# Perceiver block: latent-cache cross-attention, self-attention and a gated feed-forward

A Trainium2 kernel in raw Bass, and a series of changes to it. Each change is traced through the code, then its result is given.

The kernel runs as a sequence of blocks; `cross_attention` goes through 16 tiles of four batches ("quarters"), each tile in 16 steps of one 128-row score chunk. In a step the tensor engine scores two chunks ahead and turns the previous chunk's weights, the vector engine finds the peak and normalises, and the scalar engine exponentiates and copies turned weights to SBUF. Every fourth step `mix` sums one quarter's values into one of the two banks of `mix_ps`; the scalar engine then rounds that bank into `mixed[0]` and the vector engine stores the remainder in `mixed[1]`. `project` multiplies a whole tile's two parts by the output weights during the next tile, and `add_out` adds the result to `x1`. Counting semaphores such as `mix_done`, `mix_rounded`, `mix_stored` and `out_done` order the engines, while the dictionaries `rounds`, `stores` and `shares` say at which step each engine issues its part.

## The inputs

The reference program's inputs, by name, type and shape:

~~~text
x: float32 [64, 32, 512]
ctx_512: float32 [64, 257, 128]
L0_xattn_Wq: float32 [2048, 512]
L0_xattn_w_kc_q: float32 [16, 128, 384]
L0_xattn_w_kc_kv: float32 [16, 128, 128]
L0_xattn_W_qr: float32 [16, 384, 64]
L0_xattn_W_kr: float32 [16, 128, 64]
L0_xattn_Wo: float32 [512, 2048]
L0_attn_basis_q: float32 [64, 512]
L0_attn_phase_q: float32 [512, 64]
L0_attn_amp_q: float32 [512, 64]
L0_attn_basis_k: float32 [64, 512]
L0_attn_phase_k: float32 [512, 64]
L0_attn_amp_k: float32 [512, 64]
L0_attn_basis_v: float32 [64, 512]
L0_attn_phase_v: float32 [512, 64]
L0_attn_amp_v: float32 [512, 64]
L0_attn_basis_o: float32 [64, 512]
L0_attn_phase_o: float32 [512, 64]
L0_attn_amp_o: float32 [512, 64]
L0_ffn_amp_w: float32 [512, 512]
L0_ffn_amp_b: float32 [512]
L0_ffn_ph_w: float32 [512, 512]
L0_ffn_ph_b: float32 [512]
L0_ffn_ent_w: float32 [2, 512, 2048]
L0_ffn_ent_b: float32 [2, 2048]
L0_ffn_ent_pw: float32 [2, 2048, 512]
L0_ffn_ent_pb: float32 [2, 512]
L0_ffn_path_w: float32 [2, 2, 512, 512]
L0_ffn_path_b: float32 [2, 2, 512]
L0_ffn_phase: float32 [2, 2, 512]
L0_ffn_ln3_g: float32 [2, 512]
L0_ffn_ln3_b: float32 [2, 512]
L0_ffn_ln4_g: float32 [2, 512]
L0_ffn_ln4_b: float32 [2, 512]
~~~

## The kernel

This version passes the check below. Parts that the changes do not touch are left out, as marked.

~~~python
from contextlib import ExitStack
import numpy as np
import concourse.bass as bass
from concourse import mybir
ALU = mybir.AluOpType
ACT = mybir.ActivationFunctionType
F32 = mybir.dt.float32
F32R = mybir.dt.float32r
AX_X = mybir.AxisListType.X
P = 128
B, S, D = 64, 32, 512
L, DC = 257, 128
H, K = 16, 128
DQ, R = 384, 64
HARM, HD = 64, 32
FE = 2048
TILES = B * S // P
BT = P // S
CD, CQ, CF = D // P, DQ // P, FE // P
SG = 8
NSG = S // SG
HG = 4
EPS = 1e-5
PI = float(np.pi)
W_Q, W_KCQ, W_QR, W_QR2, W_KR, W_KV, W_O, W_ALL = np.cumsum([0, D, DQ, CQ * R, CQ * R, P, P, D]).tolist()
def wait(engine, sem, value):
    if isinstance(value, int) and value <= 0:
        return
    engine.wait_ge(sem, value)
def repeat(engine, count, body):
    body(0)
    with engine.Fori(1, count) as i:
        body(i)
# ... lines 34 to 37 left out
def low_part(nc, low, value, high):
    return nc.vector.tensor_tensor(low, value, high.bitcast(F32), ALU.subtract)
class Chain:
    def __init__(self, engine, sem, per_turn=0):
        self.engine, self.sem, self.per_turn, self.base, self.n = engine, sem, per_turn, 0, 0
# ... lines 43 to 50 left out
def normalise_input(nc, x, x_t, ident, eps):
    with ExitStack() as ctx:
        sb = lambda n, s: ctx.enter_context(nc.sbuf_tensor(n, s, F32))
        sem = lambda n: ctx.enter_context(nc.semaphore(n))
# ... lines 55 to 59 left out
        flipped = ctx.enter_context(nc.psum_tensor("a_flipped", [P, 2, D], F32))
# ... lines 61 to 66 left out
        def _(sp):
            def body(i):
                for u in range(4):
                    wait(sp, normed, 4 * i + u - 3)
                    sp.dma_start(xin[:, u], x_tiles[bass.ds(4 * i + u, 1)].rearrange("t p d -> p (t d)")).then_inc(x_loaded[u], 16)
            repeat(sp, TILES // 4, body)
        @block.vector
        def _(dve):
            chain = Chain(dve, chained, 5)
            def body(i):
                chain.turn(i)
                for u in range(4):
                    dve.wait_ge(x_loaded[u], 16 * (i + 1))
                    chain(nc.vector.tensor_reduce(total[:, u:u + 1], xin[:, u], AX_X, ALU.add))
                nc.vector.tensor_scalar(neg_mean[:], total[:], -1.0 / D, None, ALU.mult).then_inc(centred, 1)
                dve.wait_ge(rooted, i + 1)
                chain(nc.vector.reciprocal(rstd[:], deviation[:]))
                for u in range(4):
                    wait(dve, turned, 4 * i + u - 3)
                    nc.vector.tensor_scalar(xn[:, u], xin[:, u], neg_mean[:, u:u + 1], rstd[:, u:u + 1], ALU.add,
                                            ALU.mult).then_inc(normed, 1)
                dve.wait_ge(normed, 4 * i + 4)
            repeat(dve, TILES // 4, body)
        @block.tensor
        def _(pe):
            def body(i):
                for u in range(4):
                    pe.wait_ge(normed, 4 * i + u + 1)
                    wait(pe, stored, 4 * i + u - 1)
                    for c in range(CD):
                        last = nc.tensor.transpose(flipped[:, u % 2, c * P:(c + 1) * P], xn[:, u, c * P:(c + 1) * P], ident[:])
                    last.then_inc(turned, 1)
            repeat(pe, TILES // 4, body)
        @block.scalar
        def _(act):
            def body(i):
                act.wait_ge(centred, i + 1)
                for u in range(4):
                    wait(act, squared, 4 * i + u)
                    nc.scalar.activation(scratch[:], xin[:, u], ACT.Square, bias=neg_mean[:, u:u + 1],
                                         accum_out=squares[:, u:u + 1]).then_inc(squared, 1)
                act.wait_ge(squared, 4 * i + 4)
                nc.scalar.activation(deviation[:], squares[:], ACT.Sqrt, bias=eps[:], scale=1.0 / D).then_inc(rooted, 1)
                for u in range(4):
                    act.wait_ge(turned, 4 * i + u + 1)
                    nc.scalar.activation(
                        x_t[:, :, :, bass.ds((4 * i + u) * BT, BT)].rearrange("p c s b -> p c b s"),
                        flipped[:, u % 2].rearrange("p (c b s) -> p c b s", c=CD, b=BT), ACT.Copy).then_inc(stored, 1)
            repeat(act, TILES // 4, body)
def query_path(nc, packed, rope_q, x_t, w_vo_dram, q_dram):
    with ExitStack() as ctx:
        sb = lambda n, s: ctx.enter_context(nc.sbuf_tensor(n, s, F32))
        sem = lambda n: ctx.enter_context(nc.semaphore(n))
# ... lines 120 to 128 left out
        ps = ctx.enter_context(nc.psum_tensor("b_ps", [P, 8, D], F32))
# ... lines 130 to 138 left out
        STEPS = HG * NSG
        TURNS = H // HG
        LAST = TURNS * STEPS
# ... lines 142 to 144 left out
        def a_count(i, hh, g):
            return (NSG + 1) * (HG * i + hh) + g + 1
        @block.sync
        def _(sp):
            def load(i, hh):
                wait(sp, qc_done, NSG * (HG * (i - 1) + hh + 1))
                sp.dma_start(w[:, hh], packed[bass.ds(HG * i + hh, 1)].rearrange("h p n -> p (h n)")).then_inc(w_loaded[hh], 16)
# ... lines 152 to 155 left out
            def store_weights(i, hh):
                sp.wait_ge(a_stored, a_count(i, hh, NSG))
                sp.dma_start(w_vo_dram[:, bass.ds(HG * i + hh, 1)].rearrange("p h n -> p (h n)"), w_vo[:, hh % 2]).then_inc(w_vo_out[hh % 2], 16)
# ... lines 159 to 182 left out
            def body(i):
                for hh, g, m in turn_steps:
                    n = STEPS * i + m
                    if g == 0:
                        pool.wait_ge(w_loaded[hh], 16 * (i + 1))
                    wait(pool, rot_ready, n - 1)
                    rotated(nc.gpsimd, sin_part[:, m % 2], hh, g, W_QR2, 1).then_inc(sin_ready, 1)
# ... lines 190 to 202 left out
            def body(i):
                first = isinstance(i, int)
                for hh, g, m in turn_steps:
                    n = STEPS * i + m
                    if g == 0:
                        dve.wait_ge(w_loaded[hh], 16 * (i + 1))
                    wait(dve, m_done, n - 1)
                    rotated(nc.vector, rot[:, m % 2], hh, g, W_QR, 0).then_inc(cos_ready, 1)
                    if m or not first:
                        store_m(n - 1, (m - 1) % 2)
                    dve.wait_ge(sin_ready, n + 1)
                    dve.wait_ge(cos_ready, n + 1)
                    nc.vector.tensor_tensor(rot[:, m % 2], rot[:, m % 2], sin_part[:, m % 2], ALU.add).then_inc(rot_ready, 1)
                    if m >= 3 or not first:
                        if (m - 3) % (STEPS // 2) == 0 and not (first and m == 3):
                            wait(dve, staged_out[(m - 3) // (STEPS // 2)], 16 * i)
                        store_qc(n - 3, m - 3)
# ... lines 220 to 260 left out
            def body(i):
                first = isinstance(i, int)
                for hh, g, m in turn_steps:
                    n = STEPS * i + m
                    project_query(i, hh, g)
                    product_m(n, m, hh)
                    if g == NSG - 1:
                        output_weight(i, hh)
                    if m >= 2 or not first:
                        carry_query(n - 2, m - 2)
                    if m >= 1 or not first:
                        reduce_query(n - 1, m - 1, i)
# ... lines 273 to 277 left out
        def _(act):
            def store_qr(n, m):
                act.wait_ge(qr_done, n + 1)
                wait(act, qc_done, n - 1)
                nc.scalar.activation(qr_sb[:, m % 2], ps[0:R, 4 + m % 2], ACT.Copy).then_inc(qr_stored, 1)
            def body(i):
                first = isinstance(i, int)
                for hh, g, m in turn_steps:
                    n = STEPS * i + m
                    act.wait_ge(a_done, a_count(i, hh, g))
                    wait(act, qr_done, n - 1)
                    nc.scalar.activation(q_sb[:, m % 2], ps[:, (hh + g) % 2], ACT.Copy).then_inc(a_stored, 1)
                    if g == NSG - 1:
                        act.wait_ge(a_done, a_count(i, hh, NSG))
                        if hh >= 2 or not first:
                            act.wait_ge(w_vo_out[hh % 2], 16 * (2 * i + hh // 2))
                        nc.scalar.activation(w_vo[:, hh % 2], ps[:, (hh + NSG) % 2], ACT.Copy).then_inc(a_stored, 1)
                    if m >= 1 or not first:
                        store_qr(n - 1, m - 1)
            repeat(act, TURNS, body)
            store_qr(LAST - 1, STEPS - 1)
def cross_attention(nc, cache_t, rope_kv, x, q_dram, w_vo_dram, x1, stat, ident):
    with ExitStack() as ctx:
        sb = lambda n, s, dtype=F32: ctx.enter_context(nc.sbuf_tensor(n, s, dtype))
        pair = lambda n, s: [sb(f"{n}_{part}", s, F32R) for part in ("high", "low")]
        sem = lambda n: ctx.enter_context(nc.semaphore(n))
        CH = H // HG
        STEPS = BT * CH
        table = sb("c_table", [P, 2, L])
        raw = sb("c_raw", [P, BT, L])
        swapped = sb("c_swapped", [P, BT, L])
        part = sb("c_part", [P, 2, L])
        kv_t = sb("c_kv_t", [P, BT, L])
        kv = sb("c_kv", [P, BT, 2, P])
        kv_end = sb("c_kv_end", [1, BT, P])
        q = sb("c_q", [P, BT, H * S])
        peak = sb("c_peak", [P, 4])
        total = sb("c_total", [P, 4])
        inverse = sb("c_inverse", [P, 4])
        e = sb("c_e", [P, 4, L])
        e_t = sb("c_e_t", [P, 2, 2, H * S])
        e_t_end = sb("c_e_t_end", [1, 2, H * S])
        mixed = pair("c_mixed", [P, H, BT, S])
        w_vo = pair("c_w_vo", [P, H, D])
        w_vo_raw = sb("c_w_vo_raw", [P, 4, D])
        scratch = sb("c_scratch", [P, D])
        row_sum, neg_mean, squares = (sb(f"c_{n}", [P, 1]) for n in ("row_sum", "neg_mean", "squares"))
        sc_ps = ctx.enter_context(nc.psum_tensor("c_sc_ps", [P, 2, D], F32))
        et_ps = ctx.enter_context(nc.psum_tensor("c_et_ps", [P, 2, D], F32))
        mix_ps = ctx.enter_context(nc.psum_tensor("c_mix_ps", [P, 2, D], F32))
        out_ps = ctx.enter_context(nc.psum_tensor("c_out_ps", [P, D], F32))
        kv_ps = ctx.enter_context(nc.psum_tensor("c_kv_ps", [P, D], F32))
        table_loaded, x_loaded = sem("c_table_loaded"), sem("c_x_loaded")
        q_loaded = [sem(f"c_q_loaded{u}") for u in range(BT)]
        raw_loaded = [sem(f"c_raw_loaded{u}") for u in range(BT)]
        rotated_, kv_turned, kv_stored, pool_chained = sem("c_rotated"), sem("c_kv_turned"), sem("c_kv_stored"), sem("c_pool_chained")
        scored, peaked, exped, normed = sem("c_scored"), sem("c_peaked"), sem("c_exped"), sem("c_normed")
        turned, et_stored, mix_done, mix_stored = sem("c_turned"), sem("c_et_stored"), sem("c_mix_done"), sem("c_mix_stored")
        out_done, out_free, dve_chained = sem("c_out_done"), sem("c_out_free"), sem("c_dve_chained")
        w_vo_loaded, w_vo_rounded, w_vo_split, mix_rounded = (
            sem(f"c_{n}") for n in ("w_vo_loaded", "w_vo_rounded", "w_vo_split", "mix_rounded"))
        centred, squared, kept = sem("c_centred"), sem("c_squared"), sem("c_kept")
        CHUNKS = B * CH
        block = ctx.enter_context(nc.Block())
        q_in = q_dram.rearrange("b d h s -> b d (h s)")
        @block.sync
        def _(sp):
            sp.dma_start(table[:], rope_kv).then_inc(table_loaded, 16)
            def body(i):
                for u in range(BT):
                    b = BT * i + u
                    if isinstance(i, int):
                        wait(sp, w_vo_split, u)
                        sp.dma_start(w_vo_raw[:], w_vo_dram[:, 4 * u:4 * u + 4]).then_inc(w_vo_loaded, 16)
                    wait(sp, rotated_, b - BT + 1)
                    at = bass.ds(b, 1)
                    sp.dma_start(raw[:, u], cache_t[at].rearrange("b d l -> d (b l)")).then_inc(raw_loaded[u], 16)
                    half = DC // 2
                    for lo, hi in ((0, half), (half, 0)):
                        sp.dma_start(swapped[lo:lo + half, u], cache_t[at, hi:hi + half].rearrange("b d l -> d (b l)")).then_inc(raw_loaded[u], 16)
                    wait(sp, scored, CH * (b - BT + 1))
                    sp.dma_start(q[:, u], q_in[at].rearrange("b d x -> d (b x)")).then_inc(q_loaded[u], 16)
                    if isinstance(i, int) and u == 0:
                        sp.dma_start(x1[:], x.rearrange("(t p) d -> p t d", p=P)).then_inc(x_loaded, 16)
            repeat(sp, TILES, body)
        @block.gpsimd
        def _(pool):
            pool.wait_ge(table_loaded, 16)
            def body(i):
                for u in range(BT):
                    b = BT * i + u
                    pool.wait_ge(raw_loaded[u], 48 * (i + 1))
                    nc.gpsimd.tensor_tensor(part[:, 0], raw[:, u], table[:, 0], ALU.mult).then_inc(pool_chained, 1)
                    nc.gpsimd.tensor_tensor(part[:, 1], swapped[:, u], table[:, 1], ALU.mult).then_inc(pool_chained, 1)
                    pool.wait_ge(pool_chained, 2 * b + 2)
                    wait(pool, scored, CH * (b - BT + 1))
                    wait(pool, kv_turned, b - BT + 1)
                    nc.gpsimd.tensor_tensor(kv_t[:, u], part[:, 0], part[:, 1], ALU.add).then_inc(rotated_, 1)
                    pool.wait_ge(rotated_, b + 1)
            repeat(pool, TILES, body)
        @block.vector
        def _(dve):
            def find_peak(n, j):
                dve.wait_ge(scored, n + 1)
                wait(dve, exped, n - 3)
                nc.vector.tensor_reduce(peak[:, j % 4:j % 4 + 1], sc_ps[:, j % 2, 0:L], AX_X, ALU.max,
                                        negate=True).then_inc(peaked, 1)
            def normalise(n, j):
                k = j % 4
                dve.wait_ge(exped, n + 1)
                nc.vector.reciprocal(inverse[:, k:k + 1], total[:, k:k + 1]).then_inc(dve_chained, 1)
                dve.wait_ge(dve_chained, n + 1)
                nc.vector.tensor_scalar(e[:, k], e[:, k], inverse[:, k:k + 1], None, ALU.mult).then_inc(normed, 1)
            def store_mixed(t, u):
                dve.wait_ge(mix_rounded, BT * t + u + 1)
                low_part(nc, mixed[1][:, :, u], mix_ps[:, u % 2].rearrange("p (h s) -> p h s", h=H), mixed[0][:, :, u]).then_inc(mix_stored, 1)
            def add_out(t):
                dve.wait_ge(out_done, t + 1)
                row = x1[:, bass.ds(t, 1)].rearrange("p t d -> p (t d)")
                nc.vector.scalar_tensor_tensor(row, out_ps[:], 1.0, row, ALU.mult, ALU.add, accum_out=row_sum[:]).then_inc(out_free, 1)
                dve.wait_ge(out_free, t + 2)
                nc.vector.tensor_scalar(neg_mean[:], row_sum[:], -1.0 / D, None, ALU.mult).then_inc(centred, 1)
            def keep_moments(t):
                dve.wait_ge(squared, t + 1)
                nc.vector.tensor_copy(stat[:, 0, bass.ds(t, 1)], neg_mean[:])
                nc.vector.tensor_copy(stat[:, 1, bass.ds(t, 1)], squares[:]).then_inc(kept, 1)
            def body(i):
                first = isinstance(i, int)
                for j in range(STEPS):
                    n = STEPS * i + j
                    find_peak(n, j)
                    if j or not first:
                        normalise(n - 1, j - 1)
                    if j in stores:
                        back, u = stores[j]
                        if not (first and back):
                            store_mixed(i - back, u)
                    if j == 13 and not first:
                        add_out(i - 1)
                    if j == 15 and not first:
                        keep_moments(i - 1)
            stores = {13: (0, 0), 14: (0, 1), 2: (1, 2), 6: (1, 3)}
            dve.wait_ge(x_loaded, 16)
            dve.sem_inc(out_free, 1)
            dve.sem_inc(kept, 1)
            for k in range(H // 4):
                dve.wait_ge(w_vo_rounded, k + 1)
                low_part(nc, w_vo[1][:, 4 * k:4 * k + 4], w_vo_raw[:], w_vo[0][:, 4 * k:4 * k + 4]).then_inc(w_vo_split, 1)
            repeat(dve, TILES, body)
            normalise(CHUNKS - 1, STEPS - 1)
            store_mixed(TILES - 1, BT - 2)
            store_mixed(TILES - 1, BT - 1)
            add_out(TILES - 1)
            keep_moments(TILES - 1)
        @block.scalar
        def _(act):
            def exponential(n, j):
                k = j % 4
                act.wait_ge(peaked, n + 1)
                wait(act, turned, n - 3)
                nc.scalar.activation(e[:, k], sc_ps[:, j % 2, 0:L], ACT.Exp, bias=peak[:, k:k + 1],
                                     accum_out=total[:, k:k + 1]).then_inc(exped, 1)
            def store_turned(n, b, j):
                u, c = (j // CH) % 2, j % CH
                act.wait_ge(turned, n + 1)
                if c == 0:
                    wait(act, mix_done, b - 1)
                nc.scalar.activation(e_t[:, u, :, c * P:(c + 1) * P], et_ps[:, j % 2, 0:2 * P].rearrange("p (k x) -> p k x", k=2), ACT.Copy)
                nc.scalar.activation(e_t_end[:, u, c * P:(c + 1) * P], et_ps[0:1, j % 2, 2 * P:3 * P], ACT.Copy).then_inc(et_stored, 1)
            def square_row(t):
                act.wait_ge(centred, t + 1)
                act.wait_ge(kept, t + 1)
                row = x1[:, bass.ds(t, 1)].rearrange("p t d -> p (t d)")
                nc.scalar.activation(scratch[:], row, ACT.Square, bias=neg_mean[:], accum_out=squares[:]).then_inc(squared, 1)
            def store_kv(b, u):
                act.wait_ge(kv_turned, b + 1)
                wait(act, mix_done, b - BT + 1)
                nc.scalar.activation(kv[:, u], kv_ps[:, 0:2 * P].rearrange("p (k x) -> p k x", k=2), ACT.Copy)
                nc.scalar.activation(kv_end[:, u], kv_ps[0:1, 2 * P:3 * P], ACT.Copy).then_inc(kv_stored, 1)
            def round_mixed(t, u):
                act.wait_ge(mix_done, BT * t + u + 1)
                if u == 0:
                    wait(act, out_done, t)
                nc.scalar.activation(mixed[0][:, :, u], mix_ps[:, u % 2].rearrange("p (h s) -> p h s", h=H), ACT.Copy).then_inc(mix_rounded, 1)
            for k in range(H // 4):
                act.wait_ge(w_vo_loaded, 16 * (k + 1))
                nc.scalar.activation(w_vo[0][:, 4 * k:4 * k + 4], w_vo_raw[:], ACT.Copy).then_inc(w_vo_rounded, 1)
            def body(i):
                first = isinstance(i, int)
                for j in range(STEPS):
                    n, u = STEPS * i + j, j // CH
                    exponential(n, j)
                    if j >= 2 or not first:
                        store_turned(n - 2, BT * i + (j - 2) // CH, (j - 2) % STEPS)
                    if j % CH == 1:
                        store_kv(BT * i + u, u)
                    if j in rounds:
                        back, u = rounds[j]
                        if not (first and back):
                            round_mixed(i - back, u)
                    if j == 14 and not first:
                        square_row(i - 1)
            rounds = {12: (0, 0), 13: (0, 1), 2: (1, 2), 6: (1, 3)}
            repeat(act, TILES, body)
            store_turned(CHUNKS - 2, B - 1, STEPS - 2)
            store_turned(CHUNKS - 1, B - 1, STEPS - 1)
            round_mixed(TILES - 1, BT - 2)
            round_mixed(TILES - 1, BT - 1)
            square_row(TILES - 1)
        @block.tensor
        def _(pe):
            def score(n, b, t, j):
                u, c = j // CH, j % CH
                if c == 0:
                    pe.wait_ge(q_loaded[u], 16 * (t + 1))
                    pe.wait_ge(rotated_, b + 1)
                wait(pe, exped, n - 1)
                nc.tensor.matmul(sc_ps[:, j % 2, 0:L], q[:, u, c * P:(c + 1) * P], kv_t[:, u],
                                 start=True, stop=True).then_inc(scored, 1)
            def turn_kv(b, u):
                pe.wait_ge(rotated_, b + 1)
                wait(pe, kv_stored, b)
                for k in range(2):
                    nc.tensor.transpose(kv_ps[:, k * P:(k + 1) * P], kv_t[:, u, k * P:(k + 1) * P], ident[:])
                nc.tensor.transpose(kv_ps[0:1, 2 * P:3 * P], kv_t[:, u, 2 * P:L], ident[:]).then_inc(kv_turned, 1)
            def turn_weights(n, j):
                pe.wait_ge(normed, n + 1)
                wait(pe, et_stored, n - 1)
                for k in range(2):
                    nc.tensor.transpose(et_ps[:, j % 2, k * P:(k + 1) * P], e[:, j % 4, k * P:(k + 1) * P], ident[:])
                nc.tensor.transpose(et_ps[0:1, j % 2, 2 * P:3 * P], e[:, j % 4, 2 * P:L], ident[:]).then_inc(turned, 1)
            def mix(b, u):
                pe.wait_ge(et_stored, CH * (b + 1))
                pe.wait_ge(kv_stored, b + 1)
                wait(pe, mix_stored, b - 1)
                out = mix_ps[:, u % 2]
                for k in range(2):
                    nc.tensor.matmul(out, kv[:, u, k], e_t[:, u % 2, k], start=k == 0, stop=False)
                nc.tensor.matmul(out, kv_end[:, u], e_t_end[:, u % 2], start=False, stop=True).then_inc(mix_done, 1)
            def project(t, heads):
                if heads[0] == 0:
                    pe.wait_ge(w_vo_split, H // 4)
                    pe.wait_ge(mix_stored, BT * (t + 1))
                    pe.wait_ge(out_free, t + 1)
                for h in heads:
                    last = multiply_parts(nc, out_ps[:], [a[:, h].rearrange("p b s -> p (b s)") for a in mixed],
                                          [w[:, h] for w in w_vo], h == 0, h == H - 1)
                if heads[-1] == H - 1:
                    last.then_inc(out_done, 1)
            shares = {7: range(0, 4), 8: range(4, 8), 9: range(8, 12), 11: range(12, H)}
            def body(i, first=False, final=False):
                for j in range(STEPS):
                    n, u = STEPS * i + j, j // CH
                    if not (final and j >= STEPS - 2):
                        ahead = (j + 2) % STEPS
                        t = i + (j + 2) // STEPS
                        score(n + 2, BT * t + ahead // CH, t, ahead)
                    if j % CH == 0:
                        turn_kv(BT * i + u, u)
                    if j in shares and not first:
                        project(i - 1, shares[j])
                    if j % CH == 2 and (j > CH or not first):
                        mix(BT * i + u - 1, (u - 1) % BT)
                    if j or not first:
                        turn_weights(n - 1, (j - 1) % STEPS)
            score(0, 0, 0, 0)
            score(1, 0, 0, 1)
            body(0, first=True)
            with pe.Fori(1, TILES - 1) as i:
                body(i)
            body(TILES - 1, final=True)
            turn_weights(CHUNKS - 1, STEPS - 1)
            mix(B - 1, BT - 1)
            project(TILES - 1, range(H))
def root_deviations(nc, stat, eps, name):
    with nc.semaphore(f"{name}_rooted") as rooted, nc.semaphore(f"{name}_inverted") as inverted, nc.Block() as block:
        @block.scalar
        def _(act):
            nc.scalar.activation(stat[:, 1], stat[:, 1], ACT.Sqrt, bias=eps[:], scale=1.0 / D).then_inc(rooted, 1)
        @block.vector
        def _(dve):
            dve.wait_ge(rooted, 1)
            nc.vector.reciprocal(stat[:, 1], stat[:, 1]).then_inc(inverted, 1)
            dve.wait_ge(inverted, 1)
MAGIC = 1.5 * 2.0 ** 23
TURN_HI = 6.28125
TURN_LO = 2 * PI - TURN_HI
def head_of(hh):
    chunk, k = divmod(hh, HG)
    return 8 * (chunk // 2) + 2 * k + chunk % 2
def holo_weights(nc, amp_nat, phase_nat, basis_t, basis_o, amp_o, phase_o, half_pi, basis, score_w, value_w, out_w):
    with ExitStack() as ctx:
        sb = lambda n, s: ctx.enter_context(nc.sbuf_tensor(n, s, F32))
        sem = lambda n: ctx.enter_context(nc.semaphore(n))
        NAT, OUT = CD * 3 * HARM, D
        amp = sb("h_amp", [P, NAT + OUT])
        phase = sb("h_phase", [P, NAT + OUT])
        turns = sb("h_turns", [P, NAT + OUT])
        bo = sb("h_bo", [P, CD, HARM])
        ps = ctx.enter_context(nc.psum_tensor("h_ps", [P, 8, 512], F32))
        loaded, cleared, stepped, cosined, weighed, multiplied, kept = (
            sem(f"h_{n}") for n in ("loaded", "cleared", "stepped", "cosined", "weighed", "multiplied", "kept"))
        block = ctx.enter_context(nc.Block())
        @block.sync
        def _(sp):
            sp.dma_start(phase[:, 0:NAT], phase_nat.rearrange("p t i -> p (t i)")).then_inc(loaded, 16)
            sp.wait_ge(cleared, 1)
            sp.dma_start(phase[0:HARM, NAT:], phase_o).then_inc(loaded, 16)
            sp.dma_start(amp[:, 0:NAT], amp_nat.rearrange("p t i -> p (t i)")).then_inc(loaded, 16)
            sp.wait_ge(cleared, 2)
            sp.dma_start(amp[0:HARM, NAT:], amp_o).then_inc(loaded, 16)
            sp.dma_start(bo[:], basis_o).then_inc(loaded, 16)
            sp.dma_start(basis[:], basis_t).then_inc(loaded, 16)
            sp.wait_ge(loaded, 96)
        @block.vector
        def _(dve):
            nc.vector.memset(phase[:, NAT:], 0.0).then_inc(cleared, 1)
            nc.vector.memset(amp[:, NAT:], 0.0).then_inc(cleared, 1)
            dve.wait_ge(loaded, 96)
            dve.wait_ge(cleared, 2)
            steps = (
                lambda: nc.vector.tensor_scalar(turns[:], phase[:], 1.0 / (2 * PI), MAGIC, ALU.mult, ALU.add),
                lambda: nc.vector.tensor_scalar(turns[:], turns[:], MAGIC, None, ALU.subtract),
                lambda: nc.vector.scalar_tensor_tensor(phase[:], turns[:], -TURN_HI, phase[:], ALU.mult, ALU.add),
                lambda: nc.vector.scalar_tensor_tensor(phase[:], turns[:], -TURN_LO, phase[:], ALU.mult, ALU.add),
            )
            for n, step in enumerate(steps):
                step().then_inc(stepped, 1)
                dve.wait_ge(stepped, n + 1)
            dve.wait_ge(cosined, 2)
            nc.vector.tensor_tensor(amp[:], amp[:], phase[:], ALU.mult).then_inc(weighed, 1)
            dve.wait_ge(weighed, 1)
            nc.vector.tensor_copy(out_w[:], amp[0:HARM, NAT:])
            dve.wait_ge(multiplied, 1)
            nc.vector.tensor_scalar(score_w[:].rearrange("p (t r) j -> p r t j", r=4),
                                    ps[0:HARM, 0:4, 0:4 * HARM].rearrange("p r (t j) -> p r t j", t=4),
                                    float(np.float32(1.0) / np.sqrt(np.float32(HD))), None, ALU.mult).then_inc(kept, 1)
            dve.wait_ge(kept, 1)
        @block.scalar
        def _(act):
            act.wait_ge(stepped, 4)
            nc.scalar.activation(phase[:], phase[:], ACT.Abs).then_inc(cosined, 1)
            act.wait_ge(cosined, 1)
            nc.scalar.activation(phase[:], phase[:], ACT.Sin, bias=half_pi[:], scale=-1.0).then_inc(cosined, 1)
            act.wait_ge(multiplied, 2)
            places = value_w[HARM:2 * HARM].rearrange("p (c cp k kp) j -> p c cp k kp j", c=2, cp=2, k=2)
            for r in range(4):
                for c in range(2):
                    nc.scalar.activation(places[:, c, r % 2, :, r // 2],
                                         ps[HARM:2 * HARM, 4 + r, c * 2 * HARM:(c + 1) * 2 * HARM].rearrange("p (k j) -> p k j", k=2), ACT.Copy)
        @block.tensor
        def _(pe):
            pe.wait_ge(weighed, 1)
            weights = amp[:, 0:NAT].rearrange("p (t w i) -> p t w i", t=CD, w=3)
            def rows(h):
                return slice(h % 4 * HD, h % 4 * HD + HD), h // 4
            for h in range(16):
                at, t = rows(h)
                last = nc.tensor.matmul(ps[0:HARM, h % 4, t * HARM:(t + 1) * HARM], weights[at, t, 0], weights[at, t, 1],
                                        start=True, stop=True)
            last.then_inc(multiplied, 1)
            for hh in range(16):
                h, c, k = head_of(hh), hh // 8, hh % 4 // 2
                at, t = rows(h)
                last = nc.tensor.matmul(ps[HARM:2 * HARM, 4 + h % 4, (2 * c + k) * HARM:(2 * c + k + 1) * HARM], weights[at, t, 2], bo[at, t],
                                        start=True, stop=True)
            last.then_inc(multiplied, 1)
def self_attention(nc, x1, stat, basis, score_w, value_w, out_w, ident):
    with ExitStack() as ctx:
        sb = lambda n, s: ctx.enter_context(nc.sbuf_tensor(n, s, F32))
        sem = lambda n: ctx.enter_context(nc.semaphore(n))
        HH = 16
        xn = sb("d_xn", [P, 2, D])
        xn_t = sb("d_xn_t", [P, CD, P])
        reduced = sb("d_reduced", [P, 2, 2, P])
        u_sb = sb("d_u", [P, 2, BT, HG, S])
        shifted = sb("d_shifted", [P, 2, HH, S])
        e = sb("d_e", [P, 2, HH, S])
        peak, total, inverse = (sb(f"d_{n}", [P, 2, HH]) for n in ("peak", "total", "inverse"))
        e_t = sb("d_e_t", [P, HH, P])
        z_sb = sb("d_z", [P, HH, HARM])
        ro_sb = sb("d_ro", [HARM, P])
        scratch = sb("d_scratch", [P, D])
        row_sum, neg_mean, squares = (sb(f"d_{n}", [P, 1]) for n in ("row_sum", "neg_mean", "squares"))
        ps = ctx.enter_context(nc.psum_tensor("d_ps", [P, 8, D], F32))
        T_BANK, R_BANK, U_BANK, S_BANK, P_BANK, Z_BANK = 0, 1, 2, 4, 5, 6
        fetched, normed, turned, turned_out = sem("d_fetched"), sem("d_normed"), sem("d_turned"), sem("d_turned_out")
        reduced_done, reduced_out = sem("d_reduced_done"), sem("d_reduced_out")
        u_done, u_out_a, u_out_d = sem("d_u_done"), sem("d_u_out_a"), sem("d_u_out_d")
        scored, peaked, shifted_out, exped, summed, inverted, weighed = (
            sem(f"d_{n}") for n in ("scored", "peaked", "shifted_out", "exped", "summed", "inverted", "weighed"))
# ... lines 669 to 673 left out
        TURNS = TILES // 2
        block = ctx.enter_context(nc.Block())
        def row_of(t):
            return x1[:, bass.ds(t, 1)].rearrange("p t d -> p (t d)")
# ... lines 678 to 686 left out
            def body(i):
                for v in range(2):
                    t = 2 * i + v
                    wait(pool, turned, t - 1)
                    nc.gpsimd.tensor_tensor(xn[:, v], row_of(t), stat[:, 0, bass.ds(t, 1)].to_broadcast([P, D]), ALU.add).then_inc(fetched, 1)
                    pool.wait_ge(fetched, t + 1)
                    nc.gpsimd.tensor_tensor(xn[:, v], xn[:, v], stat[:, 1, bass.ds(t, 1)].to_broadcast([P, D]), ALU.mult).then_inc(normed, 1)
            repeat(pool, TURNS, body)
        @block.tensor
        def _(pe):
# ... lines 697 to 755 left out
            def project(t):
                pe.wait_ge(ro_out, t + 1)
                nc.tensor.matmul(ps[:, P_BANK], ro_sb[:], out_w[:], start=True, stop=True).then_inc(out_done, 1)
# ... lines 759 to 777 left out
            with pe.Fori(1, TURNS) as i:
                step(2 * i, 0)
                step(2 * i + 1, 1)
            step(TILES, 0, last=True)
        @block.vector
        def _(dve):
# ... lines 784 to 822 left out
            with dve.Fori(1, TURNS) as i:
                step(2 * i, 0)
                step(2 * i + 1, 1)
            step(TILES, 0, last=True)
        @block.scalar
        def _(act):
# ... lines 829 to 861 left out
            with act.Fori(1, TURNS) as i:
                step(2 * i, 0)
                step(2 * i + 1, 1)
            step(TILES, 0, last=True)
def fold_weights(nc, ent_in, ent_out, path, columns, rows, half_pi, ident, folded, bias, out_norm):
    LAYERS, PW, QUARTERS = 2, 2, 4
    PB, PH = LAYERS, LAYERS + LAYERS * PW
    with ExitStack() as ctx:
        sb = lambda n, s: ctx.enter_context(nc.sbuf_tensor(n, s, F32))
        sem = lambda n: ctx.enter_context(nc.semaphore(n))
        NR = LAYERS + 2 * LAYERS * PW + 2
# ... lines 873 to 881 left out
        ps = ctx.enter_context(nc.psum_tensor("f_ps", [P, CD, D], F32))
        bias_ps = ctx.enter_context(nc.psum_tensor("f_bias_ps", [P, D], F32))
# ... lines 884 to 889 left out
        KQ = CF // QUARTERS
        GAIN, OFFSET, ENT_B = 0, 4 * CD, 8 * CD
        MODS = slice(PH, PH + LAYERS * PW)
# ... lines 893 to 1014 left out
def feed_forward(nc, x2, stat, gate_w, gate_b, folded, bias, out_norm, eps, half_pi, ident, out):
    with ExitStack() as ctx:
        sb = lambda n, s, dtype=F32: ctx.enter_context(nc.sbuf_tensor(n, s, dtype))
        pair = lambda n, s: [sb(f"{n}_{part}", s, F32R) for part in ("high", "low")]
        sem = lambda n: ctx.enter_context(nc.semaphore(n))
        G, STEPS = 4, 4
        UNITS, TURNS = G * STEPS, TILES // G
        T = G * P
# ... lines 1023 to 1033 left out
        turn_ps = ctx.enter_context(nc.psum_tensor("e_turn_ps", [P, 2, D], F32))
        mm_ps = ctx.enter_context(nc.psum_tensor("e_mm_ps", [P, 4, D], F32))
# ... lines 1036 to 1046 left out
        MM = UNITS - G
        def row_of(t):
            return x2[:, bass.ds(t, 1)].rearrange("p t d -> p (t d)")
# ... lines 1050 to 1054 left out
            def body(i):
                sp.wait_ge(summed, G * (i + 1))
                sp.dma_start(out_tiles[bass.ds(i, 1)].rearrange("i p u d -> p (i u) d"), y[:]).then_inc(stored, 16)
# ... lines 1058 to 1062 left out
            def body(i):
                for u in range(G):
                    t = G * i + u
                    wait(pool, x_turned, t - G + 1)
                    nc.gpsimd.tensor_tensor(xn[:, u], row_of(t), stat[:, 0, bass.ds(t, 1)].to_broadcast([P, D]), ALU.add).then_inc(fetched, 1)
                    pool.wait_ge(fetched, t + 1)
                    nc.gpsimd.tensor_tensor(xn[:, u], xn[:, u], stat[:, 1, bass.ds(t, 1)].to_broadcast([P, D]), ALU.mult).then_inc(normed, 1)
                for u in range(G):
                    t = G * i + u
                    done = 2 * t
                    pool.wait_ge(y_normed, UNITS * i + MM + u + 1)
                    nc.gpsimd.tensor_tensor(y[:, u], y[:, u], out_norm[:, 0], ALU.mult).then_inc(gained, 1)
                    pool.wait_ge(gained, done + 1)
                    nc.gpsimd.tensor_tensor(y[:, u], y[:, u], out_norm[:, 1], ALU.add).then_inc(gained, 1)
            repeat(pool, TURNS, body)
        RING = 2 * CD + UNITS
# ... lines 1079 to 1125 left out
            def body(i):
                for u in range(G):
                    turn_input(G * i + u, u)
                pe.wait_ge(x_split, G * (i + 1))
                for r in range(2 * CD):
                    gate(i, r)
                for q in range(UNITS):
                    multiply(i, q)
                    if 2 <= q < MM + 2:
                        turn_y(i, q - 2)
# ... lines 1136 to 1177 left out
            def store_turned(i, q):
                j, u = divmod(q, G)
                act.wait_ge(y_turned, MM * i + q + 1)
                act.wait_ge(multiplied, UNITS * i + q + 1)
                nc.scalar.activation(h_t[0][:, :, u * P:(u + 1) * P], turn_ps[:, q % 2].rearrange("p (c x) -> p c x", c=CD), ACT.Copy).then_inc(y_out, 1)
# ... lines 1183 to 1211 left out
            def body(i):
                for u in range(G):
                    at = slice(u * P, (u + 1) * P)
                    dve.wait_ge(x_turned_out, G * i + u + 1)
                    low_part(nc, xn_t[1][:, :, at], turn_ps[:, u % 2].rearrange("p (c x) -> p c x", c=CD), xn_t[0][:, :, at]).then_inc(x_split, 1)
                dve.wait_ge(sined, i + 1)
                for f in range(CD):
                    dve.wait_ge(sigmad, CD * i + f + 1)
                    nc.vector.scalar_tensor_tensor(angle[:, f], angle[:, f], float(np.sqrt(2.0)), sigma[:, f], ALU.mult, ALU.mult).then_inc(h_ready, 1)
                for f in range(CD):
                    dve.wait_ge(h_rounded, CD * i + f + 1)
                    low_part(nc, h_t[1][:, f], angle[:, f], h_t[0][:, f]).then_inc(h_split, 1)
                for q in range(UNITS):
                    if 3 <= q < MM + 3:
                        split_turned(i, q - 3)
                    take(i, q)
                    if q:
                        normalise(i, q - 1)
                normalise(i, UNITS - 1)
                for u in range(G):
                    dve.wait_ge(gained, 2 * (G * i + u + 1))
                    nc.vector.scalar_tensor_tensor(y[:, u], y[:, u], 1.0, row_of(G * i + u), ALU.mult, ALU.add).then_inc(summed, 1)
            repeat(dve, TURNS, body)
def perceiver_block(nc, x, cache_t, packed, rope_q, rope_kv, amp_nat, phase_nat, basis_t, basis_o, amp_o, phase_o,
                    ent_in, ent_out, path, columns, rows, gate_w, gate_b, out):
    q_dram = nc.dram_tensor("carried_queries", (B, DC, H, S), F32, kind="Internal").ap()
    w_vo_dram = nc.dram_tensor("output_weights", (P, H, D), F32, kind="Internal").ap()
    with ExitStack() as ctx:
        sb = lambda n, s: ctx.enter_context(nc.sbuf_tensor(n, s, F32))
        ident = sb("ident", [P, P])
        stat = sb("stat", [P, 2, TILES])
        eps = sb("eps", [P, 1])
        half_pi = sb("half_pi", [P, 1])
        ready = ctx.enter_context(nc.semaphore("ident_ready"))
# ... lines 1246 to 1255 left out
        with nc.sbuf_tensor("x_t", [P, CD, S, B], F32) as x_t:
            normalise_input(nc, x, x_t, ident, eps)
            query_path(nc, packed, rope_q, x_t, w_vo_dram, q_dram)
        x1 = sb("x1", [P, TILES, D])
        cross_attention(nc, cache_t, rope_kv, x, q_dram, w_vo_dram, x1, stat, ident)
        root_deviations(nc, stat, eps, "x1")
        with ExitStack() as scope:
            basis, score_w, value_w, out_w = (scope.enter_context(nc.sbuf_tensor(n, shape, F32)) for n, shape in (
# ... lines 1264 to 1267 left out
        folded = [ctx.enter_context(nc.sbuf_tensor(f"folded_{part}", [P, 4, CD, D], F32R)) for part in ("high", "low")]
# ... lines 1269 to 1277 left out
def kernel(**inputs):
# ... lines 1279 to 1321 left out
    args = [nc.dram_tensor(name, a.shape, mybir.dt.from_np(a.dtype), kind="ExternalInput").ap() for name, a in arrays.items()]
    out = nc.dram_tensor("out", (B * S, D), F32, kind="ExternalOutput").ap()
# ... lines 1324 to 1327 left out
~~~

## The check

Each version is built for the chip and then run in the instruction-level simulator with its race detector on. The run must end, and the outputs must be finite and agree with the reference within bounds. A version can fail by a data race (a PSUM bank conflict among them), a semaphore race, a deadlock, NaN or inf, wrong values, a read of memory that it has not written, or a refusal by the build. The simulator fills memory that was never written with NaN and refuses most reads of bytes that still belong to an earlier tile.

## Change 1, to the kernel above

This one passes the check and is taken as given; a later change starts from it.

~~~diff
--- before.py
+++ after.py
@@ -416,7 +416,7 @@
                         add_out(i - 1)
                     if j == 15 and not first:
                         keep_moments(i - 1)
-            stores = {13: (0, 0), 14: (0, 1), 2: (1, 2), 6: (1, 3)}
+            stores = {14: (0, 0), 15: (0, 1), 2: (1, 2), 5: (1, 3)}
             dve.wait_ge(x_loaded, 16)
             dve.sem_inc(out_free, 1)
             dve.sem_inc(kept, 1)
@@ -477,7 +477,7 @@
                             round_mixed(i - back, u)
                     if j == 14 and not first:
                         square_row(i - 1)
-            rounds = {12: (0, 0), 13: (0, 1), 2: (1, 2), 6: (1, 3)}
+            rounds = {12: (0, 0), 13: (0, 1), 0: (1, 2), 4: (1, 3)}
             repeat(act, TILES, body)
             store_turned(CHUNKS - 2, B - 1, STEPS - 2)
             store_turned(CHUNKS - 1, B - 1, STEPS - 1)
@@ -524,7 +524,7 @@
                                           [w[:, h] for w in w_vo], h == 0, h == H - 1)
                 if heads[-1] == H - 1:
                     last.then_inc(out_done, 1)
-            shares = {7: range(0, 4), 8: range(4, 8), 9: range(8, 12), 11: range(12, H)}
+            shares = {5: range(0, 3), 7: range(3, 6), 8: range(6, 9), 9: range(9, 12), 11: range(12, H)}
             def body(i, first=False, final=False):
                 for j in range(STEPS):
                     n, u = STEPS * i + j, j // CH
~~~

## Change 2, to the kernel above

~~~diff
--- before.py
+++ after.py
@@ -416,7 +416,7 @@
                         add_out(i - 1)
                     if j == 15 and not first:
                         keep_moments(i - 1)
-            stores = {13: (0, 0), 14: (0, 1), 2: (1, 2), 6: (1, 3)}
+            stores = {13: (0, 0), 14: (0, 1), 1: (1, 2), 5: (1, 3)}
             dve.wait_ge(x_loaded, 16)
             dve.sem_inc(out_free, 1)
             dve.sem_inc(kept, 1)
@@ -477,11 +477,10 @@
                             round_mixed(i - back, u)
                     if j == 14 and not first:
                         square_row(i - 1)
-            rounds = {12: (0, 0), 13: (0, 1), 2: (1, 2), 6: (1, 3)}
+            rounds = {12: (0, 0), 13: (0, 1), 15: (0, 2), 3: (1, 3)}
             repeat(act, TILES, body)
             store_turned(CHUNKS - 2, B - 1, STEPS - 2)
             store_turned(CHUNKS - 1, B - 1, STEPS - 1)
-            round_mixed(TILES - 1, BT - 2)
             round_mixed(TILES - 1, BT - 1)
             square_row(TILES - 1)
         @block.tensor
~~~

The change rounds quarter 2 at step 15 of its own tile and quarter 3 at step 3, stores both one step earlier, and drops one closing `round_mixed`. Two things are to be checked: whether every quarter of every tile, the last included, is rounded exactly once in order, and whether `mix_done` for quarter 2 can arrive without anything the scalar engine issues after step 15.

`rounds` issues quarters 0, 1 and 2 of tile i at scalar steps 12, 13 and 15, and quarter 3 at step 3 of tile i + 1. In tile 0 the test `first and back` skips only step 3, which has no earlier tile. Tile 15 rounds quarters 0 to 2 in the loop, and the closing `round_mixed(TILES - 1, BT - 1)` makes the 64th increment. The order is 4t + u throughout, so `store_mixed(TILES - 1, BT - 2)` finds its 63 and the last store its 64. Each quarter is rounded once.

`round_mixed(i, 2)` waits for `mix_done` 4i + 3, added by `mix` at tensor step 14. That `mix` needs `et_stored` 16i + 12 (scalar step 13), `kv_stored` 4i + 3 (scalar step 9) and `mix_stored` 4i + 1 (vector step 13). The score before it needs `exped` 16i + 15, the exponential of scalar step 14. Nothing later is asked of the scalar engine. The store of quarter 0 is inside that `mix_stored` count, so the vector read of bank 0 has ended before quarter 2 is rounded from it. The stores at vector steps 1 and 5 take the roundings of scalar step 15 of the tile before and of scalar step 3, which await no peak found after those steps.

Verdict: it passes the check.

Result: the version passed the check.

## Change 3, on top of change 1

~~~diff
--- before.py
+++ after.py
@@ -481,7 +481,6 @@
             repeat(act, TILES, body)
             store_turned(CHUNKS - 2, B - 1, STEPS - 2)
             store_turned(CHUNKS - 1, B - 1, STEPS - 1)
-            round_mixed(TILES - 1, BT - 2)
             round_mixed(TILES - 1, BT - 1)
             square_row(TILES - 1)
         @block.tensor
~~~

The change removes the call `round_mixed(TILES - 1, BT - 2)` that follows the scalar engine's loop. Two things are to be checked: whether `rounds` inside the loop already covers quarter `BT - 2` of the last tile in `mixed[0]`, and whether `mix_rounded` still reaches the count that `store_mixed(TILES - 1, BT - 1)` awaits.

`rounds` holds `0: (1, 2), 4: (1, 3)`: quarters 2 and 3 of a tile are rounded at steps 0 and 4 of the next tile. The loop makes 16 passes, so quarters 2 and 3 of tile 15 have no next pass. In the loop tiles 0 to 14 give four increments each and tile 15 gives two: 62. With the call removed, only `round_mixed(TILES - 1, BT - 1)` follows, so nothing rounds quarter 2 of the last tile, and `mixed[0][:, :, 2]` keeps tile 14's values.

`store_mixed(TILES - 1, BT - 2)` waits for 4·15 + 2 + 1 = 63. Quarter 3's rounding supplies that number, so this store passes and subtracts the stale high part, a second fault that no wait catches. `store_mixed(TILES - 1, BT - 1)` waits for 64, but the total is 63 and the scalar engine has no rounding left.

The vector engine stops there. `mix_stored` stays at 63 while the last `project` awaits 64, and `square_row(TILES - 1)` awaits `centred` 16, which `add_out` behind the stopped store would raise. The block never ends, before the stale values reach an output.

Verdict: it deadlocks.

Result: the version deadlocked.

~~~text
DeadlockException: Deadlock detected!
simulate(): machine quiescent with 10 timeline(s) still parked — deadlock:
  The program has branches, so an instruction said to be still to come may never run.
  Core 0: DVE is stuck at I-2823 (TensorTensor, kernel.py:39): c_mix_rounded (Sem160) is 63 and must be >= 64. Everything found on this core that adds to it has run; ACT I-3157 (Activation, kernel.py:461) is the last in program order.
  Core 0: PL is stuck at I-3894 (EventSemaphore): barrier_Pool_Activation_PE_DVE_SP_gather (Sem96) is 1 and must be >= 4. SP I-3913 (Drain, just before kernel.py:582) would add 1, but comes 1 instruction after I-3892, where SP is stuck; 26 more instructions would add to it.
[cut]
~~~

## Change 4, on top of change 2

~~~diff
--- before.py
+++ after.py
@@ -477,7 +477,7 @@
                             round_mixed(i - back, u)
                     if j == 14 and not first:
                         square_row(i - 1)
-            rounds = {12: (0, 0), 13: (0, 1), 15: (0, 2), 3: (1, 3)}
+            rounds = {12: (0, 0), 13: (0, 1), 2: (1, 2), 6: (1, 3)}
             repeat(act, TILES, body)
             store_turned(CHUNKS - 2, B - 1, STEPS - 2)
             store_turned(CHUNKS - 1, B - 1, STEPS - 1)
@@ -523,7 +523,7 @@
                                           [w[:, h] for w in w_vo], h == 0, h == H - 1)
                 if heads[-1] == H - 1:
                     last.then_inc(out_done, 1)
-            shares = {7: range(0, 4), 8: range(4, 8), 9: range(8, 12), 11: range(12, H)}
+            shares = {5: range(0, 3), 7: range(3, 6), 8: range(6, 9), 9: range(9, 12), 11: range(12, H)}
             def body(i, first=False, final=False):
                 for j in range(STEPS):
                     n, u = STEPS * i + j, j // CH
~~~

The change rounds quarters 2 and 3 at steps 2 and 6 of the next tile and starts `project` at step 5. Two things are to be checked: whether `store_mixed` at steps 1 and 5 can get its `mix_rounded` count without the scalar engine needing a later `peaked`, and whether the last tile's quarter `BT - 2` is still rounded before its store.

`stores` keeps `1: (1, 2)`, while `rounds` now has `2: (1, 2)`. Take i = 1, the first tile where neither entry is skipped by `first and back`. At vector step 1, after `find_peak(17)` has brought `peaked` to 18, `store_mixed(0, 2)` waits for `mix_rounded` 3. Tile 0 rounded only quarters 0 and 1, so the count is 2. The third increment is `round_mixed(0, 2)` at scalar step 2, which stands behind `exponential(18)` in the same step. That call begins with `act.wait_ge(peaked, n + 1)`, 19, and the 19th increment is `find_peak(18)` at vector step 2, behind the waiting store. Vector waits for scalar and scalar for vector, so the circle is closed. The tensor engine then stops too: score 20 at its step 2 needs `exped` 19. Steps 5 and 6 repeat the pattern for quarter 3 but are not reached.

The last tile's quarter `BT - 2` is a second fault. Its entry lies in a following pass that does not exist, and the only closing call rounds `BT - 1`, leaving `mix_rounded` one short. The circle in the second tile comes first.

Verdict: it deadlocks.

Result: the version deadlocked.

~~~text
DeadlockException: Deadlock detected!
simulate(): machine quiescent with 10 timeline(s) still parked — deadlock:
  Core 0: ACT waits for DVE, DVE waits for ACT.
  The program has branches, so an instruction said to be still to come may never run.
  Core 0: ACT is stuck at I-2987 (EventSemaphore, just before kernel.py:438): c_peaked (Sem147) is 18 and must be >= 19. DVE I-2625 (TensorReduce, kernel.py:383) adds 1 on each pass of its loop, and DVE is stuck in that loop at I-2648; 15 more instructions would add to it.
  Core 0: DVE is stuck at I-2648 (TensorTensor, kernel.py:39): c_mix_rounded (Sem160) is 2 and must be >= 3. ACT I-3002 (Activation, kernel.py:461) would add 1, but comes 6 instructions after I-2987, where ACT is stuck; 4 more instructions would add to it.
[cut]
~~~
